# A change to a kernel

A Trainium2 kernel in raw Bass. Each change is traced through the code before it is run; then its result is given, and at the end why.

## The inputs

From the reference program:

~~~python
kernel_name = 'mk_metaformer_d4_conv_nchw256_r4_b13ede'
~~~

The reference program's inputs, by name, type and shape:

~~~text
x: float32 [4, 64, 16, 16]
L0_conv_fc_w: float32 [64, 64]
L0_conv_fc_b: float32 [64]
L0_conv_dist_w: float32 [16, 64]
L0_conv_bn_gamma: float32 [64]
L0_conv_bn_beta: float32 [64]
L0_ffn_router_w: float32 [8, 64]
L0_ffn_w1: float32 [8, 682, 64]
L0_ffn_w2: float32 [8, 64, 682]
L0_ffn_w3: float32 [8, 682, 64]
L1_conv_Wq: float32 [64, 64]
L1_conv_Wk: float32 [16, 64]
L1_conv_Wv: float32 [16, 64]
L1_conv_gamma_q: float32 [64]
L1_conv_beta_q: float32 [64]
L1_conv_gamma_v: float32 [16]
L1_conv_beta_v: float32 [16]
L1_conv_pos_w: float32 [16, 1, 7, 7]
L1_conv_pos_b: float32 [16]
L1_ffn_Wr: float32 [64, 8]
L1_ffn_br: float32 [8]
L1_ffn_W1: float32 [8, 64, 128]
L1_ffn_b1: float32 [8, 128]
L1_ffn_W2: float32 [8, 128, 64]
L1_ffn_b2: float32 [8, 64]
L1_ffn_gamma: float32 [64]
L1_ffn_beta: float32 [64]
L2_conv_w_qkv: float32 [384, 64, 3, 3]
L2_conv_head_scale: float32 [8]
L2_conv_w_out: float32 [64, 128, 1, 1]
L2_conv_gamma: float32 [64]
L2_conv_beta: float32 [64]
L2_ffn_gate_w: float32 [64, 8]
L2_ffn_gate_b: float32 [8]
L2_ffn_w1: float32 [8, 64, 256]
L2_ffn_b1: float32 [8, 256]
L2_ffn_w2: float32 [8, 256, 64]
L2_ffn_b2: float32 [8, 64]
L3_conv_w_l: float32 [32, 64, 3, 3]
L3_conv_s_l: float32 [32]
L3_conv_o_l: float32 [32]
L3_conv_w_r: float32 [32, 64, 3, 3]
L3_conv_s_r: float32 [32]
L3_conv_o_r: float32 [32]
L3_conv_w_t: float32 [32, 64, 3, 3]
L3_conv_s_t: float32 [32]
L3_conv_o_t: float32 [32]
L3_conv_w_b: float32 [32, 64, 3, 3]
L3_conv_s_b: float32 [32]
L3_conv_o_b: float32 [32]
L3_conv_w2: float32 [64, 32, 3, 3]
L3_conv_s2: float32 [64]
L3_conv_o2: float32 [64]
L3_conv_w1: float32 [64, 64, 1, 1]
L3_conv_s1: float32 [64]
L3_conv_o1: float32 [64]
L3_ffn_W_gat: float32 [64, 16]
L3_ffn_att_src: float32 [4, 4]
L3_ffn_att_dst: float32 [4, 4]
L3_ffn_b_gat: float32 [16]
L3_ffn_ln_gamma: float32 [16]
L3_ffn_ln_beta: float32 [16]
L3_ffn_W1: float32 [4, 64, 128]
L3_ffn_b1: float32 [4, 128]
L3_ffn_W2: float32 [4, 128, 64]
L3_ffn_b2: float32 [4, 64]
L3_ffn_edge_index: int32 [2, 262144]
~~~

## The kernel

This version passes the check below. Parts that the changes do not touch are left out, as marked.

~~~python
from contextlib import ExitStack
import numpy as np
import concourse.bass as bass
from concourse import mybir
F32 = mybir.dt.float32
F32R = mybir.dt.float32r
F16 = mybir.dt.float16
I32 = mybir.dt.int32
ALU = mybir.AluOpType
ACT = mybir.ActivationFunctionType
AX = mybir.AxisListType
P = 128
C = 64
B, HH, WW = 4, 16, 16
N = HH * WW
T = B * N
NB = T // P
HALF = 512
BIG = 1.0e30
class Chain:
    def __init__(self, sem):
        self.sem, self.n, self.base = sem, 0, 0
    def __call__(self, eng, ins):
        ins.then_inc(self.sem, 1)
        self.n += 1
        eng.wait_ge(self.sem, self.n + self.base)
    def go_on(self, ins):
        ins.then_inc(self.sem, 1)
        self.n += 1
    def before_last(self, eng):
        eng.wait_ge(self.sem, self.n + self.base - 1)
class Shared:
    def __init__(self, nc, ctx):
        self.nc, self.ctx, self.sems, self.norms, self.backs, self.pads = nc, ctx, {}, 0, 0, 0
        self.dve_step = Chain(self.sem("dve_step"))
        self.act_step = Chain(self.sem("act_step"))
        sb = lambda name, shape: ctx.enter_context(nc.sbuf_tensor(name, shape, F32))
        self.X = sb("X", [P, NB, C])
        self.Xn = sb("Xn", [P, NB, C])
        self.sq = sb("sq", [P, NB, C])
        self.moments = sb("moments", [P, NB, 8])
        self.stat = sb("stat", [P, 4, NB])
        self.XT = sb("XT", [C + 1, T])
        self.Y = sb("Y", [C, T])
        self.Y2 = sb("Y2", [P, HALF])
        self.ident = sb("ident", [P, P])
        self.PS = ctx.enter_context(nc.psum_tensor("PS", [P, 8, HALF], F32))
    def sem(self, name):
        if name not in self.sems:
            self.sems[name] = self.nc.alloc_semaphore(name)
        return self.sems[name]
    def retire(self):
        kept = ("dve_step", "act_step", "norm_", "y_", "padded_zero", "early_", "l3k_")
        done = [n for n in self.sems if not n.startswith(kept)]
        self.nc.clear_and_free_semaphores([self.sems.pop(n) for n in done])
# ... lines 56 to 58 left out
def norm_vector(v, m, eps):
    k = m.norms + 1
    do = lambda ins: m.dve_step(v, ins)
    var, dev, rdev = (m.stat[:, j, :] for j in range(1, 4))
# ... lines 63 to 69 left out
    v.tensor_scalar(var.unsqueeze(2), m.moments[:, :, 7:8], eps, None, ALU.add).then_inc(m.sem("norm_var"), 1)
    do(v.tensor_tensor(m.Xn[:], m.X[:], m.moments[:, :, 6:7].broadcast_to(full), ALU.subtract))
    v.wait_ge(m.sem("norm_dev"), k)
# ... lines 73 to 91 stand in the diff
    for j in range(NB):
        last = t.transpose(m.PS[0:C, j // 4, (j % 4) * P:(j % 4 + 1) * P], m.Xn[:, j, :], m.ident[:])
        if j % 4 == 3:
            last.then_inc(m.sem("norm_turned"), 1)
    t.wait_ge(m.sem("norm_xt"), 2 * k)
def back_tensor(t, m, stacked=False):
    t.wait_ge(m.sem("y_ready"), m.backs + 1)
    if stacked:
        for j in range(NB // 2):
            last = t.transpose(m.PS[:, 7, j * P:(j + 1) * P], m.Y2[:, j * P:(j + 1) * P], m.ident[:])
    else:
        for j in range(NB):
            last = t.transpose(m.PS[:, 7, j * C:(j + 1) * C], m.Y[:, j * P:(j + 1) * P], m.ident[0:C, 0:C])
# ... lines 105 to 110 left out
def back_vector(v, m, stacked=False):
    y, view = turned_result(m, stacked)
    v.wait_ge(m.sem("y_turned"), m.backs + 1)
    m.dve_step(v, v.tensor_tensor(view(m.X), view(m.X), y, ALU.add))
def batch_stats_vector(v, m, rows, src, stats, agg, eps, gamma, beta, scale, shift, tag):
    do = lambda ins: m.dve_step(v, ins)
    for j, s in enumerate(src):
        do(v.bn_stats(stats[0:rows, j, :], s))
    do(v.bn_aggr(agg[0:rows, 0:2], stats[0:rows, 0:len(src), :]))
# ... lines 120 to 122 left out
    do(v.tensor_tensor(scale, gamma, agg[0:rows, 4:5], ALU.mult))
    do(v.tensor_tensor(agg[0:rows, 5:6], agg[0:rows, 0:1], scale, ALU.mult))
    v.tensor_tensor(shift, beta, agg[0:rows, 5:6], ALU.subtract).then_inc(m.sem(tag + "_affine"), 1)
    v.wait_ge(m.sem(tag + "_affine"), 1)
def batch_stats_scalar(a, m, rows, agg, tag):
    a.wait_ge(m.sem(tag + "_var"), 1)
    a.activation(agg[0:rows, 3:4], agg[0:rows, 2:3], ACT.Sqrt).then_inc(m.sem(tag + "_dev"), 1)
# ... lines 130 to 152 left out
def load_stage(nc, m, w):
    with ExitStack() as ctx:
# ... lines 155 to 158 left out
        def _(sp):
            sp.dma_start(m.ident[:], w["ident"]).then_inc(loaded, 16)
            sp.dma_start(xc[:].rearrange("c (b n) -> c b n", b=B), w["x"]).then_inc(loaded, 16)
            sp.dma_start(m.XT[C:C + 1, :], w["ones"]).then_inc(loaded, 16)
# ... lines 163 to 191 left out
EMB, NEAR = 16, 24
FAR2 = float(np.nextafter(np.float32(100.0), np.float32(200.0)))
DIST_ROWS = 64 + EMB
def l0_conv_stage(nc, m, w, ew):
    k = m.norms + 1
    with ExitStack() as ctx:
        sb = lambda name, shape: ctx.enter_context(nc.sbuf_tensor("l0c_" + name, shape, F32))
        dist_w, fc_w, bn = sb("dist_w", [C, EMB]), sb("fc_w", [C + 1, C]), sb("bn", [C, 2])
# ... lines 200 to 210 left out
        S = lambda name: m.sem("l0c_" + name)
# ... lines 212 to 214 left out
        def _(sp):
            sp.dma_start(dist_w[:], w["l0_dist_w"]).then_inc(S("w"), 16)
            sp.dma_start(fc_w[:], w["l0_fc_w"]).then_inc(S("w"), 16)
            sp.dma_start(bn[:], w["l0_bn"]).then_inc(S("w"), 16)
# ... lines 219 to 233 left out
        def _(a):
            norm_scalar(a, m)
            a.wait_ge(S("emb"), 1)
            for h in range(2):
# ... lines 238 to 240 left out
                a.copy(right[0:EMB, half], m.PS[0:EMB, 2 + h, :]).then_inc(S("rows"), 1)
                a.mul(left[0:EMB, half], m.PS[0:EMB, 2 + h, :], 2.0).then_inc(S("rows"), 1)
                a.activation(left[32:32 + EMB, half], m.PS[0:EMB, 2 + h, :], ACT.Square).then_inc(S("rows"), 1)
                a.activation(right[64:64 + EMB, half], m.PS[0:EMB, 2 + h, :], ACT.Square).then_inc(S("rows"), 1)
            a.wait_ge(S("lin"), 1)
            a.copy(lin[:, :, 0:C], m.PS[:, 6, :].rearrange("p (n c) -> p n c", n=NB)).then_inc(S("lin_sb"), 1)
            for b in range(B):
                a.wait_ge(S("inc_turned"), b + 1)
                a.copy(incT[:, 2 * b:2 * b + 2, :], m.PS[:, 2 + b, :].rearrange("p (a n) -> p a n", a=2)).then_inc(S("incT"), 1)
            batch_stats_scalar(a, m, C, agg, "l0c_bn")
            a.wait_ge(m.sem("l0c_bn_affine"), 1)
            for h in range(2):
                part = slice(h * HALF, (h + 1) * HALF)
                a.activation(lo[:, part], m.PS[0:C, h, :], ACT.Identity, bias=aff[:, 1:2], scale=aff[:, 0:1]).then_inc(S("act"), 1)
                a.activation(sig[:, part], m.PS[0:C, h, :], ACT.Sigmoid, bias=aff[:, 1:2], scale=aff[:, 0:1]).then_inc(S("act"), 1)
        @block.tensor
        def _(t):
# ... lines 258 to 266 left out
            for b in range(B):
                img = slice(b * N, (b + 1) * N)
                for j in range(2):
                    rows = slice(b * N + j * P, b * N + (j + 1) * P)
                    dst = m.PS[:, 2 + b, j * N:(j + 1) * N]
                    last = t.matmul(dst, left[:, rows], right[:, img], start=True, stop=True)
                last.then_inc(S("dist"), 1)
            t.transpose(m.PS[:, 7, 0:P], m.ident[:], m.ident[:]).then_inc(S("eye"), 1)
# ... lines 275 to 310 left out
        def _(v):
# ... lines 312 to 316 left out
            def nearest(b):
# ... lines 318 to 320 left out
                for r in range(NEAR // 8):
                    src = near if r == 0 else work
# ... lines 323 to 329 left out
            def incidence(b):
# ... lines 331 to 334 left out
                for j in range(2):
                    d = work[:, 2 * b + j, j * P:(j + 1) * P]
                    ins = v.tensor_tensor(d, d, m.PS[:, 7, 0:P], ALU.max)
# ... lines 338 to 351 left out
            def token_means(h):
# ... lines 353 to 356 left out
                v.tensor_tensor(part, part, m.Xn[:, 4 * h:4 * h + 4, :], ALU.add).then_inc(S("mixed"), 1)
# ... lines 358 to 382 left out
HP = -(-HID // -(-HID // P))
# ... lines 384 to 386 left out
class L0Weights:
# ... lines 388 to 398 left out
    def sem(self, name):
        return self.m.sem("early_" + name)
    def load(self, sp, w):
        S, full, tail = self.sem, HT[:-1], HT[-1]
# ... lines 403 to 418 left out
    def split(self, g):
        S = self.sem
        for e in range(E0):
# ... lines 422 to 426 left out
            w2, high, low = self.w2[0:HP, e], self.w2p[0:HP, e, :, 0:C], self.w2p[0:HP, e, :, C:2 * C]
# ... lines 428 to 430 left out
            g.tensor_tensor(low, w2, high, ALU.subtract).then_inc(S("split2"), 1)
def l0_ffn_stage(nc, m, w, ew):
    with ExitStack() as ctx:
# ... lines 434 to 443 left out
        S = lambda name: m.sem("l0f_" + name)
# ... lines 445 to 479 left out
        def _(t):
# ... lines 481 to 533 left out
            t.wait_ge(m.sem("y_ready"), m.backs + 1)
# ... lines 535 to 539 left out
        def _(a):
            norm_scalar(a, m)
            a.wait_ge(m.sem("norm_xt"), 2 * m.norms + 2)
            a.copy(xs[0:C, :], m.XT[0:C, :]).then_inc(S("xs"), 1)
            a.wait_ge(m.sem("early_rw"), 32)
            a.copy(pick[:], ew.sel[:]).then_inc(S("pick"), 1)
            softmax_scalar(a, m, prob[:, :, 0:E0], "l0f", 1)
            def high(q):
# ... lines 548 to 551 left out
                a.copy(hid_hi[0:k, q % HIDS, :], hid[0:k, q % HIDS, :]).then_inc(S("hid_hi"), 1)
            def take(e, h):
# ... lines 554 to 556 left out
                a.copy(ysb[:, e % 2, h, :], m.PS[:, h, :]).then_inc(S("ysb"), 1)
# ... lines 558 to 573 left out
        def _(v):
# ... lines 575 to 605 left out
            v.tensor_tensor(fold[:], m.ident[:, 0:C], m.ident[:, C:2 * C], ALU.add).then_inc(S("fold"), 1)
            norm_vector(v, m, 1e-5)
            v.wait_ge(S("xs"), 1)
            v.tensor_tensor(xs[C:2 * C, :], m.XT[0:C, :], xs[0:C, :], ALU.subtract).then_inc(S("xs"), 1)
# ... lines 610 to 652 left out
def l1_conv_stage(nc, m, w):
    with ExitStack() as ctx:
# ... lines 655 to 671 left out
        S = lambda name: m.sem("l1c_" + name)
# ... lines 673 to 676 left out
        def _(sp):
# ... lines 678 to 683 left out
            for dst, src in ((bn6[:, 0:2, :], "l1_bnv"), (bn6[:, 2:6, :], "l1_bnq"), (bn7[:, 0, :], "l1_bnv7")):
                sp.dma_start(dst, w[src]).then_inc(S("bn"), 16)
            for dst, src in ((pos_w, "l1_pos_w"), (pos_b, "l1_pos_b"), (pick, "l1_pick")):
                sp.dma_start(dst[:], w[src]).then_inc(S("w"), 16)
            sp.wait_ge(S("vimg"), B)
            for r in range(R1):
                sp.dma_start(vrow[r * VD:(r + 1) * VD], vimg[:, :, r:r + HH, :]).then_inc(S("vrow"), 16)
        @block.gpsimd
        def _(g):
# ... lines 693 to 698 left out
            for k, (whole, high, low) in enumerate(parts):
# ... lines 700 to 704 left out
                g.tensor_tensor(low, whole, high, ALU.subtract).then_inc(S("split"), 1)
        @block.tensor
        def _(t):
# ... lines 708 to 724 left out
            for g in range(2):
                for b in range(B):
                    dst = m.PS[:, 2 + 2 * g + b // 2, (b % 2) * N:(b % 2 + 1) * N]
# ... lines 728 to 739 left out
        def _(a):
            norm_scalar(a, m)
            a.wait_ge(m.sem("norm_xt"), 2 * m.norms + 2)
            a.copy(xs[0:C, :], m.XT[0:C, :]).then_inc(S("xs"), 1)
            def take(j):
                a.wait_ge(S("proj"), j + 1)
                a.copy(proj[:, j - 1, :].rearrange("p (k f) -> p k f", k=2), m.PS[:, bank(j):bank(j) + 2, :]).then_inc(S("taken"), 1)
            def deviations(agg, tag):
                a.wait_ge(S(tag + "_var"), 1)
                a.activation(agg[:, :, 3:4], agg[:, :, 2:3], ACT.Sqrt).then_inc(S(tag + "_dev"), 1)
# ... lines 750 to 759 left out
            a.activation(junk[0:1, 0:1], m.ident[0:1, 0:1], ACT.Identity).then_inc(S("taken"), 1)
# ... lines 761 to 765 left out
            def normalise(j):
                a.activation(proj[:, j, :], proj[:, j, :], ACT.Identity, bias=aff6[:, j, 1:2], scale=aff6[:, j, 0:1]).then_inc(S("normed"), 1)
# ... lines 768 to 783 left out
        def _(v):
# ... lines 785 to 787 left out
            v.tensor_tensor(xs[C:2 * C, :], m.XT[0:C, :], xs[0:C, :], ALU.subtract).then_inc(S("xs"), 1)
            v.wait_ge(S("bn"), 48)
            def statistics(j, agg):
# ... lines 791 to 795 left out
                for h in range(2):
                    src = proj[:, j - 1, h * HALF:(h + 1) * HALF] if j else m.PS[0:rows, bank(0) + h, :]
# ... lines 798 to 800 left out
            def affine(agg, aff, bn, tag):
# ... lines 802 to 807 left out
                v.tensor_tensor(aff[:, :, 1:2], bn[:, :, 1:2], agg[:, :, 5:6], ALU.subtract).then_inc(S(tag + "_affine"), 1)
# ... lines 809 to 840 left out
def l1_ffn_stage(nc, m, w):
    with ExitStack() as ctx:
# ... lines 843 to 861 left out
        S = lambda name: m.sem("l1f_" + name)
# ... lines 863 to 866 left out
        def _(sp):
            for k in range(2):
                sp.dma_start(raw[k * C:(k + 1) * C, :, :], w["l1_w1"]).then_inc(S("raw"), 16)
            for dst, src in ((wr, "l1_wr"), (br, "l1_br"), (b1, "l1_b1"), (w2, "l1_w2"), (b2, "l1_b2"),
                             (lnw, "l1_ln"), (pickb, "pick4"), (ones, "ones4")):
                sp.dma_start(dst[:], w[src]).then_inc(S("w"), 16)
# ... lines 873 to 923 left out
        def _(a):
# ... lines 925 to 929 left out
            a.wait_ge(m.sem("norm_xt"), 2 * m.norms + 2)
            a.copy(xs[0:C, :], m.XT[0:C, :]).then_inc(S("xs"), 1)
# ... lines 932 to 936 left out
            a.copy(gateT[:], m.PS[0:E1, 4, 0:B]).then_inc(S("gateT"), 1)
# ... lines 938 to 946 left out
            a.activation(m.stat[:, 2, :], m.stat[:, 1, :], ACT.Sqrt).then_inc(S("dev"), 1)
        @block.vector
        def _(v):
# ... lines 950 to 952 left out
            v.wait_ge(m.sem("norm_xt"), 2 * m.norms + 2)
            do(v.tensor_reduce(mean[:], m.XT[0:C, :].rearrange("c (b n) -> c b n", b=B), AX.X, ALU.add))
            v.tensor_scalar(mean[:], mean[:], 1.0 / N, None, ALU.mult).then_inc(S("mean"), 1)
            v.wait_ge(S("xs"), 1)
            v.tensor_tensor(xs[C:2 * C, :], m.XT[0:C, :], xs[0:C, :], ALU.subtract).then_inc(S("xs"), 1)
# ... lines 958 to 980 left out
            for b in range(B):
                ins = v.tensor_tensor(w2g[:, b], w2[:], over(gateW[:, b, :], [F1, E1, C]), ALU.mult)
                ins.then_inc(S("w2g"), 1) if b == B - 1 else do(ins)
            v.wait_ge(m.sem("y_turned"), m.backs + 1)
# ... lines 985 to 1000 left out
    m.norms += 1
    m.backs += 1
HEADS2, D2 = 8, 16
INNER2 = HEADS2 * D2
PADH, PADW = HH + 2, WW + 2
TAPS = [(dy, dx) for dy in range(3) for dx in range(3)]
PAIRS = [(dy, dx) for dy in (0, 2) for dx in range(3)]
QUAD = 32
def l2_conv_stage(nc, m, w):
    with ExitStack() as ctx:
        sb = lambda name, shape, dt=F32: ctx.enter_context(nc.sbuf_tensor("l2c_" + name, shape, dt))
        wqkv, wo, bn = sb("wqkv", [P, len(PAIRS), 3, P]), sb("wo", [P, 2, C]), sb("bn", [P, 2])
        hs, parity = sb("hs", [P, HEADS2]), sb("parity", [P, 2])
        same = sb("same", [P, 2, P])
        dis = sb("dis", [P, 2 * N])
        far = sb("far", [P, HEADS2, 2 * N])
        pb = sb("pb", [P, HEADS2, 2 * N])
        ones, smooth = sb("ones", [P, QUAD]), sb("smooth", [P, 1])
        rz = sb("rz", [P, 2, N])
        xp = sb("xp", [P, B, PADH, PADW])
        q, q2, k2 = sb("q", [P, T]), sb("q2", [P, T]), sb("k2", [P, T])
        kz = sb("kz", [P, 2, T])
        vc, vt = sb("vc", [P, T]), sb("vt", [P, NB, HEADS2, QUAD])
        row, sign = sb("row", [P, 4]), sb("sign", [P, 2, 2])
        root, root_hi, root_b = sb("root", [P, 2, T]), sb("root_hi", [P, 2, T], F32R), sb("root_b", [P, 2, T])
        norms = [sb("kn", [P, 2, T], F32R), sb("qn", [P, 2, T], F32R)]
        R, W = 4, 2
        den, wgt, att = sb("den", [P, R, 2, 2 * N]), sb("wgt", [P, W, 2, 2 * N]), sb("att", [P, R, 2, 2 * N])
        o = sb("o", [P, 2, T])
        stats, agg, aff = sb("stats", [P, 2, 6]), sb("agg", [P, 8]), sb("aff", [P, 2])
        S = lambda name: m.sem("l2c_" + name)
        nw = 6 + 16
        quads = [(p, b) for p in range(2) for b in range(B)]
        n = 2 * len(quads)
# ... lines 1035 to 1046 stand in the diff
                    rows = slice(QUAD * r, QUAD * (r + 1))
                    sp.dma_start(same[:, p, rows], w["head"][:, g, 0:QUAD]).then_inc(S("w"), 16)
                    sp.dma_start(wo[rows, p, :], w["l2_wo"][QUAD * (g % 4):QUAD * (g % 4 + 1), g // 4, :]).then_inc(S("w"), 16)
        @block.gpsimd
        def _(g_):
            g_.memset(xp[:], 0.0).then_inc(m.sem("padded_zero"), 1)
            g_.wait_ge(m.sem("padded_zero"), m.pads + 1)
            g_.memset(vt[:], 0.0).then_inc(S("vt_zero"), 1)
            g_.wait_ge(S("vt_zero"), 1)
            g_.wait_ge(S("far"), HEADS2)
            for u in range(n):
                g_.wait_ge(S("log"), u + 1)
# ... lines 1059 to 1067 stand in the diff
                                    start=(j == 0), stop=(j == len(PAIRS) - 1))
                last.then_inc(S("conv"), 1)
            def norm_rows(c):
                x, p = roots[c]
# ... lines 1072 to 1082 stand in the diff
                r, p = g // 2, g % 2
                for j in range(2):
# ... lines 1085 to 1107 stand in the diff
                        at = b * N + z * P
                        last = t.matmul(m.PS[:, 4 + r % 2, z * N:(z + 1) * N], norms[0][rows, p, at:at + P], norms[1][rows, p, b * N:(b + 1) * N],
                                        start=True, stop=True, tile_position=(QUAD * r, 0))
                last.then_inc(S("den"), 1)
            def scores(k):
                p, b = quads[k]
# ... lines 1114 to 1122 stand in the diff
                        at = b * N + z * P
                        last = t.matmul(m.PS[:, r, z * N:(z + 1) * N], kz[rows, p, at:at + P], q[rows, b * N:(b + 1) * N],
                                        start=True, stop=True, tile_position=(QUAD * r, 0))
                last.then_inc(S("scores"), 1)
# ... lines 1127 to 1132 stand in the diff
                    for r in range(4):
                        last = t.matmul(m.PS[QUAD * r:QUAD * (r + 1), 6 + k % 2, 0:N], vt[:, 2 * b + z, head_of(r, p), :],
# ... lines 1135 to 1146 stand in the diff
                if 2 * k + 3 < n:
                    sums(2 * k + 3)
                if k:
                    values(k - 1)
                if 2 * k + 4 < n:
                    sums(2 * k + 4)
# ... lines 1153 to 1155 left out
                t.wait_ge(S("o"), len(quads) - 2 + 2 * h)
                for p in range(2):
                    last = t.matmul(m.PS[0:C, 4 + h, :], wo[:, p, :], o[:, p, h * HALF:(h + 1) * HALF], start=(p == 0), stop=(p == 1))
                last.then_inc(S("out"), 1)
# ... lines 1160 to 1166 stand in the diff
            for g in range(HEADS2):
# ... lines 1168 to 1176 stand in the diff
                a.wait_ge(S("sums"), c + 1)
                if c >= 2:
                    a.wait_ge(S("norms"), c - 1)
# ... lines 1180 to 1189 stand in the diff
                a.wait_ge(S("den"), u + 1)
                if u >= R:
                    a.wait_ge(S("wgt"), u - R + 1)
                a.activation(den[:, u % R], m.PS[:, 4:6, :], ACT.Ln, bias=smooth[:, 0:1]).then_inc(S("log"), 1)
# ... lines 1194 to 1206 left out
            for h in range(2):
                ins = a.activation(m.Y[:, h * HALF:(h + 1) * HALF], m.PS[0:C, 4 + h, :], ACT.Relu, bias=aff[0:C, 1:2], scale=aff[0:C, 0:1])
                ins.then_inc(m.sem("y_ready"), 1) if h else m.act_step(a, ins)
        @block.vector
        def _(v):
            do = lambda ins: m.dve_step(v, ins)
            v.memset(ones[:], 1.0).then_inc(S("ones"), 1)
# ... lines 1214 to 1219 stand in the diff
            do(v.tensor_scalar(hs[:], hs[:], 0.4 - 0.003, 0.003, ALU.mult, ALU.add))
            do(v.tensor_tensor(hs[:], hs[:], hs[:], ALU.mult))
            do(v.tensor_scalar(hs[:], hs[:], -2.0, None, ALU.mult))
            do(v.reciprocal(hs[:], hs[:]))
            for g in range(HEADS2):
                v.tensor_scalar(far[:, g], dis[:], hs[:, g:g + 1], None, ALU.mult).then_inc(S("far"), 1)
            for x in range(2):
                high = (row[:, 0:2], row[:, 0:3:2])[x]
                low = (row[:, 2:4], row[:, 1:4:2])[x]
                do(v.tensor_tensor(sign[:, x, 1:2], low[:, 0:1], low[:, 1:2], ALU.add))
# ... lines 1230 to 1232 left out
            v.reciprocal(rz[:].rearrange("p z n -> p (z n)"), m.PS[:, 5, :]).then_inc(S("rz"), 1)
            def split_rows(c):
                x, p = roots[c]
                v.wait_ge(S("root"), c + 1)
                if c >= 2:
                    v.wait_ge(S("norms"), c - 1)
                do(v.tensor_scalar(root_b[:, c % 2, :], root[:, c % 2, :], sign[:, x, 1:2], None, ALU.mult))
                v.wait_ge(S("root_hi"), c + 1)
# ... lines 1241 to 1259 stand in the diff
                v.wait_ge(S("scores"), k + 1)
                if k >= 2:
                    v.wait_ge(S("values"), k - 1)
                v.tensor_tensor(att[:, u % R], wgt[:, u % W], m.PS[:, 2 * a:2 * a + 2, :], ALU.mult).then_inc(S("att"), 1)
            def result(k):
                p, b = quads[k]
                v.wait_ge(S("values"), k + 1)
                v.tensor_tensor(o[:, p, b * N:(b + 1) * N], m.PS[:, 6 + k % 2, 0:N], rz[:, p, :], ALU.mult).then_inc(S("o"), 1)
# ... lines 1268 to 1274 left out
            batch_stats_vector(v, m, C, [m.PS[0:C, 4, :], m.PS[0:C, 5, :]], stats, agg, 1e-5,
                               bn[0:C, 0:1], bn[0:C, 1:2], aff[0:C, 0:1], aff[0:C, 1:2], "l2c_bn")
            back_vector(v, m)
    m.norms += 1
    m.backs += 1
    m.pads += 1
E2, F2 = 8, 256
CAP2 = float(-(-T * 5 // (4 * E2)))
FLT_MAX = float(np.finfo(np.float32).max)
def l2_ffn_stage(nc, m, w, codes):
    with ExitStack() as ctx:
        sb = lambda name, shape, dt=F32: ctx.enter_context(nc.sbuf_tensor("l2f_" + name, shape, dt))
# ... lines 1287 to 1298 left out
        S = lambda name: m.sem("l2f_" + name)
# ... lines 1300 to 1305 left out
        def _(sp):
            for r in range(2):
                sp.dma_start(raw[r * C:(r + 1) * C, :, :], w["l2_w1"]).then_inc(S("raw"), 16)
            for dst, src in ((gw, "l2_gw"), (b1, "l2_b1"), (w2, "l2_w2"), (b2, "l2_b2")):
                sp.dma_start(dst[:], w[src]).then_inc(S("w"), 16)
# ... lines 1311 to 1321 left out
        def _(t):
            norm_tensor(t, m)
            t.wait_ge(S("w"), 64)
            for j in range(NB):
                last = t.matmul(m.PS[:, 0, j * E2:(j + 1) * E2], m.XT[:, j * P:(j + 1) * P], gw[:], start=True, stop=True)
# ... lines 1327 to 1369 left out
        def _(a):
            norm_scalar(a, m)
            a.wait_ge(m.sem("norm_xt"), 2 * m.norms + 2)
            a.copy(xs[0:C, :], m.XT[0:C, :]).then_inc(S("xs"), 1)
            softmax_scalar(a, m, prob[:, :, 0:E2], "l2f", 1)
            a.wait_ge(S("w"), 64)
            for q, (e, h, j) in enumerate(steps):
# ... lines 1377 to 1380 left out
                if q == 12:
                    a.wait_ge(S("oh_turned"), 1)
                    a.wait_ge(S("keptT"), 1)
                    a.copy(ohT[:].rearrange("e (k f) -> e k f", k=2), m.PS[0:E2, 0:2, :]).then_inc(S("ohT"), 1)
        @block.vector
        def _(v):
            do = lambda ins: m.dve_step(v, ins)
            norm_vector(v, m, 1e-5)
            v.wait_ge(m.sem("norm_xt"), 2 * m.norms + 2)
            v.wait_ge(S("xs"), 1)
            v.tensor_tensor(xs[C:2 * C, :], m.XT[0:C, :], xs[0:C, :], ALU.subtract).then_inc(S("xs"), 1)
# ... lines 1392 to 1451 left out
class Codes:
# ... lines 1453 to 1470 left out
    def sem(self, name):
        return self.m.sem("l3k_" + name)
# ... lines 1473 to 1476 left out
        S, do, go, edge, code, key = self.sem, lambda ins: self.m.dve_step(v, ins), self.m.dve_step.go_on, self.edge, self.code, self.key
# ... lines 1478 to 1501 left out
    def digits_vector(self, v):
        do, flat = lambda ins: self.m.dve_step(v, ins), self.ends[:].rearrange("p r g k -> p (r g k)")
# ... lines 1504 to 1511 left out
    def hist_tensor(self, t):
        t.wait_ge(self.sem("hot"), 2 * FINE)
        every = SLOTS // SHARE
        high, low = (self.hot[:, x].rearrange("p d n -> p (d n)") for x in range(2))
# ... lines 1516 to 1518 left out
    def first_vector(self, v):
        S, do, go, m = self.sem, lambda ins: self.m.dve_step(v, ins), self.m.dve_step.go_on, self.m
# ... lines 1521 to 1527 left out
        flat = self.rest[:].rearrange("p g k -> p (g k)")
# ... lines 1529 to 1545 left out
    def most_tensor(self, t):
        S, m = self.sem, self.m
# ... lines 1548 to 1552 left out
        t.transpose(m.PS[0:1, 7, 0:P], self.most[:, 0:1], m.ident[:])
        t.transpose(m.PS[0:1, 7, P:2 * P], self.most[:, 1:2], m.ident[:]).then_inc(S("most_turned"), 1)
    def rounds_vector(self, v):
        S, do, m, top, rounds = self.sem, lambda ins: self.m.dve_step(v, ins), self.m, self.top, self.rounds
# ... lines 1557 to 1564 left out
def l3_conv(nc, m, w, codes):
    with ExitStack() as ctx:
# ... lines 1567 to 1569 left out
        xp, pp = sb("xp", [P, B, PADH, PADW]), sb("pp", [P, B, PADH, PADW])
# ... lines 1571 to 1573 left out
        S = lambda name: m.sem("l3c_" + name)
        nw = 6
        block = ctx.enter_context(nc.Block())
        def order(buf, br, b0, nb):
            s = buf[MID * br:MID * (br + 1), b0 * N:(b0 + nb) * N]
            if br < 2:
                s = s.rearrange("p (b h w) -> p b h w", b=nb, h=HH)
                return s[:, :, :, ::-1] if br == 0 else s
            s = s.rearrange("p (b w h) -> p b h w", b=nb, w=WW)
            return s[:, :, ::-1, :] if br == 2 else s
        @block.sync
        def _(sp):
            for dst, src in ((w4, "l3_w4"), (w2, "l3_w2"), (w1, "l3_w1"), (so4, "l3_so4"), (so, "l3_so"), (keep, "keep")):
                sp.dma_start(dst[:], w[src]).then_inc(S("w"), 16)
        @block.gpsimd
        def _(g):
            g.memset(xp[:], 0.0).then_inc(m.sem("padded_zero"), 1)
            g.wait_ge(m.sem("padded_zero"), m.pads + 1)
# ... lines 1592 to 1599 stand in the diff
            for h in range(2):
                for j, (dy, dx) in enumerate(PAIRS):
                    last = t.matmul(m.PS[:, 2 + h, :], w4[:, j, :], xp[:, 2 * h:2 * h + 2, dy:dy + HH, dx:dx + WW],
# ... lines 1603 to 1606 left out
            for j, (dy, dx) in enumerate(TAPS):
                for h in range(2):
                    last = t.matmul(m.PS[0:C, h, :], w2[:, j, :], pp[:, 2 * h:2 * h + 2, dy:dy + HH, dx:dx + WW], start=(j == 0), stop=(j == 8))
            last.then_inc(S("x1"), 1)
# ... lines 1611 to 1617 stand in the diff
                for br in range(4):
                    r = slice(MID * br, MID * (br + 1))
                    for b in range(2):
                        a.activation(order(seq, br, 2 * h + b, 1).rearrange("p b h w -> p (b h) w"),
                                     m.PS[r, 2 + h, b * N:(b + 1) * N].rearrange("p (h w) -> p h w", h=HH),
                                     ACT.Relu, bias=so4[r, 1:2], scale=so4[r, 0:1]).then_inc(S("seq"), 1)
            for h in range(2):
                a.activation(x2[:, h * HALF:(h + 1) * HALF], m.PS[0:C, 4 + h, :], ACT.Identity, bias=so[:, 3:4], scale=so[:, 2:3]).then_inc(S("x2"), 1)
            a.wait_ge(S("x1"), 1)
            for h in range(2):
                a.activation(m.Y[:, h * HALF:(h + 1) * HALF], m.PS[0:C, h, :], ACT.Identity, bias=so[:, 1:2], scale=so[:, 0:1]).then_inc(S("x2"), 1)
        @block.vector
# ... lines 1630 to 1635 stand in the diff
            do(v.tensor_tensor_scan(top[:], keep[:], seq[:], 0.0, ALU.mult, ALU.max))
            v.wait_ge(S("pp_zero"), 1)
            for br in range(4):
                r = slice(MID * br, MID * (br + 1))
                for b in range(B):
                    ins = v.tensor_copy(pp[r, b, 1:1 + HH, 1:1 + WW], order(top, br, b, 1).rearrange("p b h w -> p (b h) w"))
# ... lines 1642 to 1647 left out
    m.norms += 1
    m.backs += 1
    m.pads += 1
def l3_edges(nc, m, w, codes, count, countT, wg, vecs):
    with ExitStack() as ctx:
# ... lines 1653 to 1657 left out
        S = lambda name: m.sem("l3e_" + name)
        block = ctx.enter_context(nc.Block())
        @block.sync
        def _(sp):
            sp.dma_start(iota[:], w["iota"]).then_inc(S("w"), 16)
            for dst, src in ((wg, "l3_wg"), (vecs, "l3_vecs")):
                sp.dma_start(dst[:], w[src]).then_inc(m.sem("l3f_w"), 16)
        @block.vector
        def _(v):
# ... lines 1667 to 1669 left out
            v.tensor_copy(ident16[:], m.ident[:]).then_inc(S("const"), 1)
# ... lines 1671 to 1760 left out
        def _(a):
# ... lines 1762 to 1764 left out
            def take(s):
                a.wait_ge(S("segment"), s + 1)
                for k in range(KB):
                    for h in range(2):
                        a.copy(count[:, KB * s + k, h * HALF:(h + 1) * HALF], m.PS[:, 2 * KB * (s % AGO) + 2 * k + h, :]).then_inc(S("count"), 1)
            for s in range(SEGS):
                a.activation(away[:, 0, 0:1], ident16[:, 0:1], ACT.Abs).then_inc(S(f"away{s}"), 1)
                with a.Fori(0, R) as i:
                    a.wait_ge(S(f"draw{s}"), 6 * i + 5)
                    a.wait_ge(S(f"away{s}"), 2 * i + 1)
                    for g in range(2):
# ... lines 1776 to 1780 left out
                        a.activation(hot_t[:, 4 * g:4 * g + 4, :], away[:, 4 * g:4 * g + 4, :], ACT.Relu, bias=unit[:], scale=-1.0).then_inc(S(f"hot_t{s}"), 1)
# ... lines 1782 to 1786 left out
            for q in range(0, 2 * NB, 2):
                a.wait_ge(S("turned"), q + 1)
                a.copy(countT[:, q % NB, (q // NB) * HALF:(q // NB + 1) * HALF], m.PS[:, q % 8, :]).then_inc(S("countT_even"), 1)
# ... lines 1790 to 1806 left out
def l3_attend(nc, m, w, ctx, codes, count, countT, wg, vecs):
# ... lines 1808 to 1819 left out
    low, neg = sb("low", [P, NB, HEADS3]), sb("neg", [P, NB, HEADS3])
# ... lines 1821 to 1830 left out
    S = lambda name: m.sem("l3f_" + name)
# ... lines 1832 to 1840 left out
    def _(sp):
        sp.dma_start(ring[0:16, 0, :], w["pick16"]).then_inc(S("picks"), 16)
        sp.dma_start(ring[0:8, 1, 0:HALF], w["pick8"]).then_inc(S("picks"), 16)
        for dst, src in ((w1[:], w["l3_fw1"]), (b1[:], w["l3_fb1"]), (w2[:], w["l3_fw2"]), (b2[:], w["l3_fb2"].unsqueeze(0))):
            sp.dma_start(dst, src).then_inc(S("experts_w"), 16)
    @block.tensor
    def _(t):
# ... lines 1848 to 1863 left out
        for q, (h, e) in enumerate(steps):
            if q >= 4:
                t.wait_ge(S("gelu"), q - 3)
            t.matmul(m.PS[:, q % 4, :], w1[:, e, :], m.XT[0:C, h * HALF:(h + 1) * HALF], start=True, stop=True).then_inc(S("up"), 1)
# ... lines 1868 to 1905 left out
        last.then_inc(S("sums"), 1)
# ... lines 1907 to 1911 left out
    def _(a):
        a.wait_ge(S("picks"), 32)
        a.copy(pick16[:].rearrange("r e p -> r (e p)"), ring[0:16, 0, :]).then_inc(S("pick"), 1)
        a.copy(pick8[:].rearrange("r e p -> r (e p)"), ring[0:8, 1, 0:HALF]).then_inc(S("pick"), 1)
        a.wait_ge(S("ad_turned"), 1)
        a.copy(adT[:].rearrange("e (k f) -> e k f", k=2), m.PS[0:16, 2:4, :]).then_inc(S("adT"), 1)
        for q in range(16):
            z, h, f = q // 8, (q // 2) % 4, q % 2
            a.wait_ge(S("wide_ps"), q + 1)
            dst = srcw if z == 0 else plain
            a.copy(dst[:, h, f * HALF:(f + 1) * HALF], m.PS[:, 6 + q % 2, :]).then_inc(S("wide"), 1)
# ... lines 1923 to 1927 left out
        a.copy(adT[0:8, :].rearrange("e (k f) -> e k f", k=2), m.PS[0:8, 6:8, :]).then_inc(S("topT"), 1)
# ... lines 1929 to 1932 left out
        def exp(i, u):
            a.wait_ge(S("smaller"), RING3 * i + (u + 1))
            a.activation(buffer(u), buffer(u), ACT.Exp, scale=-1.0).then_inc(S("exp"), 1)
# ... lines 1936 to 1945 left out
        a.wait_ge(S("sums"), 1)
        for f in range(2):
            a.copy(aggT[:, f * HALF:(f + 1) * HALF], m.PS[:, f, :]).then_inc(S("aggT"), 1)
        a.wait_ge(S("var"), 1)
        a.activation(m.stat[:, 2, :], m.stat[:, 1, :], ACT.Sqrt).then_inc(S("dev"), 1)
# ... lines 1951 to 2003 left out
        def turn(i, u, last=False):
# ... lines 2005 to 2077 left out
        for low in range(2):
# ... lines 2079 to 2081 left out
def layout(i):
# ... lines 2083 to 2132 left out
    w["l2_bn"] = np.tile(np.stack([a["L2_conv_gamma"], a["L2_conv_beta"]], 1), (2, 1))
# ... lines 2134 to 2173 left out
~~~

## The check

Each version is built for the chip and then run in the instruction-level simulator with its race detector on. The run must end, and the outputs must be finite and agree with the reference within bounds. A version can fail by a data race, a semaphore race, a deadlock, NaN or inf, wrong values, a read of memory that it has not written, or a refusal by the build. The simulator fills memory that was never written with NaN and refuses most reads of bytes that still belong to an earlier tile.

## Change 1, to the kernel above

~~~diff
--- before.py
+++ after.py
@@ -73,19 +73,44 @@
     do(v.reciprocal(rdev, dev))
     v.tensor_tensor(m.Xn[:], m.Xn[:], over(rdev, full), ALU.mult).then_inc(m.sem("norm_out"), 1)
     v.wait_ge(m.sem("norm_out"), k)
-def norm_scalar(a, m, padded=None):
+def norm_scalar(a, m):
     k = m.norms + 1
     a.wait_ge(m.sem("norm_var"), k)
     a.activation(m.stat[:, 2, :], m.stat[:, 1, :], ACT.Sqrt).then_inc(m.sem("norm_dev"), 1)
     for h in range(2):
         a.wait_ge(m.sem("norm_turned"), 2 * (k - 1) + h + 1)
         a.copy(m.XT[0:C, h * HALF:(h + 1) * HALF], m.PS[0:C, h, :]).then_inc(m.sem("norm_xt"), 1)
-    if padded is not None:
-        a.wait_ge(m.sem("padded_zero"), m.pads + 1)
+def image_copy(eng, m, padded, b, low):
+    src = m.PS[0:C, b // 2, (b % 2) * N:(b % 2 + 1) * N].rearrange("c (h w) -> c h w", h=HH)
+    dst = padded[low * C:(low + 1) * C, b, 1 - low:1 - low + HH, 1:1 + WW]
+    return eng.copy(dst, src) if b < 2 else eng.tensor_copy(dst, src)
+def images_scalar(a, m, padded):
+    k = m.norms + 1
+    a.wait_ge(m.sem("norm_var"), k)
+    a.activation(m.stat[:, 2, :], m.stat[:, 1, :], ACT.Sqrt).then_inc(m.sem("norm_dev"), 1)
+    a.wait_ge(m.sem("padded_zero"), m.pads + 1)
+    a.wait_ge(m.sem("norm_turned"), 2 * (k - 1) + 1)
+    for b in range(2):
         for low in range(2):
-            for b in range(B):
-                src = m.PS[0:C, b // 2, (b % 2) * N:(b % 2 + 1) * N].rearrange("c (h w) -> c h w", h=HH)
-                a.copy(padded[low * C:(low + 1) * C, b, 1 - low:1 - low + HH, 1:1 + WW], src).then_inc(m.sem("norm_pad"), 1)
+            image_copy(a, m, padded, b, low).then_inc(m.sem("norm_first"), 1)
+    a.copy(m.XT[0:C, 0:HALF], m.PS[0:C, 0, :]).then_inc(m.sem("norm_xt"), 1)
+def images_vector(v, m, padded):
+    k = m.norms + 1
+    v.wait_ge(m.sem("padded_zero"), m.pads + 1)
+    v.wait_ge(m.sem("norm_turned"), 2 * (k - 1) + 2)
+    for b in range(2, B):
+        for low in range(2):
+            image_copy(v, m, padded, b, low).then_inc(m.sem("norm_second"), 1)
+    v.tensor_copy(m.XT[0:C, HALF:T], m.PS[0:C, 1, :]).then_inc(m.sem("norm_xt"), 1)
+def images_tensor(t, m):
+    k = m.norms + 1
+    t.wait_ge(m.sem("norm_out"), k)
+    for j in range(NB):
+        last = t.transpose(m.PS[0:C, j // 4, (j % 4) * P:(j % 4 + 1) * P], m.Xn[:, j, :], m.ident[:])
+        if j % 4 == 3:
+            last.then_inc(m.sem("norm_turned"), 1)
+def image_wait(t, m, h):
+    t.wait_ge(m.sem("norm_second" if h else "norm_first"), B * (m.pads + 1))
 def norm_tensor(t, m):
     k = m.norms + 1
     t.wait_ge(m.sem("norm_out"), k)
@@ -1035,12 +1060,15 @@
         head_of = lambda r, p: 2 * r + p
         heads = lambda x, u: x[:, head_of(2 * (u % 2), quads[u // 2][0]):head_of(2 * (u % 2) + 1, quads[u // 2][0]) + 1:2, :]
         roots = [(x, p) for x in range(2) for p in range(2)]
-        root_bank = lambda c: (6, 0)[c % 2]
+        root_bank = lambda c: (6, 4)[c % 2]
         block = ctx.enter_context(nc.Block())
         @block.sync
         def _(sp):
-            for dst, src in ((hs, "l2_hs"), (dis, "dis"), (parity, "parity"), (wqkv, "l2_wqkv"), (bn, "l2_bn")):
-                sp.dma_start(dst[:], w[src]).then_inc(S("w_first" if src in ("l2_hs", "dis", "parity") else "w"), 16)
+            for z in (1, 0, 2):
+                sp.dma_start(wqkv[:, :, z, :], w["l2_wqkv"][:, :, z, :]).then_inc(S(f"w_conv{z}"), 16)
+            for dst, src in ((hs, "l2_hs"), (dis, "dis"), (parity, "parity")):
+                sp.dma_start(dst[:], w[src]).then_inc(S("w_first"), 16)
+            sp.dma_start(bn[:], w["l2_bn"]).then_inc(S("w"), 16)
             for p in range(2):
                 for r in range(4):
                     g = head_of(r, p)
@@ -1059,9 +1087,7 @@
                 g_.tensor_tensor(den[:, u % R], heads(far, u), den[:, u % R], ALU.subtract).then_inc(S("exponent"), 1)
         @block.tensor
         def _(t):
-            norm_tensor(t, m)
-            t.wait_ge(m.sem("norm_pad"), 2 * B * (m.pads + 1))
-            t.wait_ge(S("w"), 16 * (2 + 16))
+            images_tensor(t, m)
             def conv(z, h, bank):
                 for j, (dy, dx) in enumerate(PAIRS):
                     last = t.matmul(m.PS[:, bank, :], wqkv[:, j, z, :], xp[:, 2 * h:2 * h + 2, dy:dy + HH, dx:dx + WW],
@@ -1072,11 +1098,16 @@
                 t.wait_ge(S("squares"), x + 1)
                 if c >= 2:
                     t.wait_ge(S("root"), c - 1)
+                if c == 1:
+                    t.wait_ge(S("rz"), 1)
                 for h in range(2):
                     last = t.matmul(m.PS[:, root_bank(c) + h, :], same[:, p, :], (k2, q2)[x][:, h * HALF:(h + 1) * HALF], start=True, stop=True)
                 last.then_inc(S("sums"), 1)
-            conv(1, 0, 0)
-            conv(1, 1, 1)
+            for h in range(2):
+                image_wait(t, m, h)
+                t.wait_ge(S("w_conv1"), 16)
+                conv(1, h, 2 + h)
+            t.wait_ge(m.sem("norm_xt"), 2 * (m.norms + 1))
             t.wait_ge(S("pb"), HEADS2)
             t.wait_ge(S("ones"), 1)
             for g in range(HEADS2):
@@ -1085,23 +1116,25 @@
                     last = t.matmul(m.PS[QUAD * r:QUAD * (r + 1), 5, p * N:(p + 1) * N], ones[:], pb[:, g, j * N:(j + 1) * N],
                                     start=(j == 0), stop=(j == 1), tile_position=(0, QUAD * r))
             last.then_inc(S("z"), 1)
-            conv(0, 0, 2)
+            t.wait_ge(S("w"), 16 * (1 + 16))
             norm_rows(0)
-            conv(0, 1, 3)
+            t.wait_ge(S("w_conv0"), 16)
+            conv(0, 0, 0)
+            norm_rows(1)
+            conv(0, 1, 1)
+            norm_rows(2)
             t.wait_ge(S("k_done"), 2)
-            norm_rows(1)
-            conv(2, 0, 4)
-            norm_rows(2)
-            t.wait_ge(S("rz"), 1)
-            conv(2, 1, 5)
+            t.wait_ge(S("w_conv2"), 16)
+            conv(2, 0, 2)
             norm_rows(3)
+            conv(2, 1, 3)
             def sums(u):
                 p, b = quads[u // 2]
                 t.wait_ge(S("norms"), 3 + p)
                 if u:
                     t.wait_ge(S("log"), u)
                 else:
-                    t.wait_ge(S("vc"), 1)
+                    t.wait_ge(S("root"), 4)
                 for z in range(2):
                     for r in (2 * (u % 2), 2 * (u % 2) + 1):
                         rows = slice(QUAD * r, QUAD * r + 4)
@@ -1114,9 +1147,8 @@
                 if k:
                     t.wait_ge(S("att"), 2 * k)
                 else:
-                    t.wait_ge(S("vt"), 2)
+                    t.wait_ge(S("vc"), 1)
                     t.wait_ge(S("q_done"), 1)
-                    t.wait_ge(S("root"), 4)
                 for z in range(2):
                     for r in range(4):
                         rows = slice(QUAD * r, QUAD * (r + 1))
@@ -1127,6 +1159,7 @@
             def values(k):
                 p, b = quads[k]
                 t.wait_ge(S("att"), 2 * k + 2)
+                t.wait_ge(S("vt"), 2)
                 if k >= 2:
                     t.wait_ge(S("o"), k - 1)
                 for z in range(2):
@@ -1135,12 +1168,12 @@
                                         att[:, (2 * k + r // 2) % R, r % 2, z * N:(z + 1) * N],
                                         start=(z == 0), stop=(z == 1), tile_position=(0, QUAD * r))
                 last.then_inc(S("values"), 1)
+            sums(0)
             t.wait_ge(S("vc"), 1)
-            t.wait_ge(S("q_done"), 1)
             for j in range(NB):
-                last = t.transpose(m.PS[:, 2 + j // 4, (j % 4) * P:(j % 4 + 1) * P], vc[:, j * P:(j + 1) * P], m.ident[:])
+                last = t.transpose(m.PS[:, 6 + j // 4, (j % 4) * P:(j % 4 + 1) * P], vc[:, j * P:(j + 1) * P], m.ident[:])
             last.then_inc(S("v_turned"), 1)
-            for u in range(3):
+            for u in range(1, 3):
                 sums(u)
             for k in range(len(quads)):
                 scores(k)
@@ -1160,7 +1193,7 @@
             back_tensor(t, m)
         @block.scalar
         def _(a):
-            norm_scalar(a, m, xp)
+            images_scalar(a, m, xp)
             a.wait_ge(S("w_first"), 48)
             a.activation(hs[:], hs[:], ACT.Exp, scale=-1.0).then_inc(S("minus_exp"), 1)
             a.wait_ge(S("far"), HEADS2)
@@ -1168,9 +1201,9 @@
                 a.activation(pb[:, g], far[:, g], ACT.Exp).then_inc(S("pb"), 1)
             flat = lambda x: x.rearrange("p (k f) -> p k f", k=2)
             a.wait_ge(S("conv"), 2)
-            a.activation(flat(k2[:]), m.PS[:, 0:2, :], ACT.Square).then_inc(S("squares"), 1)
+            a.activation(flat(k2[:]), m.PS[:, 2:4, :], ACT.Square).then_inc(S("squares"), 1)
             for p in range(2):
-                a.activation(flat(kz[:, p, :]), m.PS[:, 0:2, :], ACT.Copy, scale=parity[:, p:p + 1]).then_inc(S("k_done"), 1)
+                a.activation(flat(kz[:, p, :]), m.PS[:, 2:4, :], ACT.Copy, scale=parity[:, p:p + 1]).then_inc(S("k_done"), 1)
             a.wait_ge(S("ones"), 2)
             def root_of(c):
                 x, p = roots[c]
@@ -1180,10 +1213,11 @@
                 a.activation(flat(root[:, c % 2, :]), m.PS[:, root_bank(c):root_bank(c) + 2, :], ACT.Sqrt, bias=smooth[:, 0:1]).then_inc(S("root"), 1)
                 a.wait_ge(S("root"), c + 1)
                 a.copy(root_hi[:, c % 2, :], root[:, c % 2, :]).then_inc(S("root_hi"), 1)
-            root_of(0)
+            for c in range(2):
+                root_of(c)
             a.wait_ge(S("conv"), 4)
-            a.activation(flat(q2[:]), m.PS[:, 2:4, :], ACT.Square).then_inc(S("squares"), 1)
-            for c in range(1, 4):
+            a.activation(flat(q2[:]), m.PS[:, 0:2, :], ACT.Square).then_inc(S("squares"), 1)
+            for c in range(2, 4):
                 root_of(c)
             a.preload_act_table_set("natural_log_exp_and_others")
             def log(u):
@@ -1214,6 +1248,7 @@
             v.memset(smooth[:], 1e-4).then_inc(S("ones"), 1)
             do(v.tensor_reduce(row[:], m.ident[:].rearrange("p (r j) -> p j r", r=4)[:, 0:4, :], AX.X, ALU.add))
             norm_vector(v, m, 1e-6)
+            images_vector(v, m, xp)
             v.wait_ge(S("minus_exp"), 1)
             do(v.tensor_scalar(hs[:], hs[:], 1.0, None, ALU.add))
             do(v.reciprocal(hs[:], hs[:]))
@@ -1241,19 +1276,19 @@
                 v.scalar_tensor_tensor(out=norms[x][:, p, :], in0=root_hi[:, c % 2, :], scalar=sign[:, x, 0:1], in1=root_b[:, c % 2, :],
                                        op0=ALU.mult, op1=ALU.add).then_inc(S("norms"), 1)
             flat = lambda x: x.rearrange("p (k f) -> p k f", k=2)
-            split_rows(0)
+            for c in range(2):
+                split_rows(c)
             v.wait_ge(S("conv"), 4)
             v.wait_ge(S("squares"), 2)
-            v.tensor_copy(flat(q[:]), m.PS[:, 2:4, :]).then_inc(S("q_done"), 1)
-            for c in range(1, 3):
+            v.tensor_copy(flat(q[:]), m.PS[:, 0:2, :]).then_inc(S("q_done"), 1)
+            for c in range(2, 4):
                 split_rows(c)
             v.wait_ge(S("conv"), 6)
-            v.tensor_copy(flat(vc[:]), m.PS[:, 4:6, :]).then_inc(S("vc"), 1)
-            split_rows(3)
+            v.tensor_copy(flat(vc[:]), m.PS[:, 2:4, :]).then_inc(S("vc"), 1)
             v.wait_ge(S("v_turned"), 1)
             v.wait_ge(S("vt_zero"), 1)
             for h in range(2):
-                v.tensor_copy(vt[:, 4 * h:4 * h + 4, :, 0:D2], m.PS[:, 2 + h, :].rearrange("p (z g d) -> p z g d", z=4, g=HEADS2)).then_inc(S("vt"), 1)
+                v.tensor_copy(vt[:, 4 * h:4 * h + 4, :, 0:D2], m.PS[:, 6 + h, :].rearrange("p (z g d) -> p z g d", z=4, g=HEADS2)).then_inc(S("vt"), 1)
             def attention(u):
                 k, a = u // 2, u % 2
                 v.wait_ge(S("wgt"), u + 1)
@@ -1592,8 +1627,10 @@
             g.memset(pp[:], 0.0).then_inc(S("pp_zero"), 1)
         @block.tensor
         def _(t):
-            norm_tensor(t, m)
-            t.wait_ge(m.sem("norm_pad"), 2 * B * (m.pads + 1))
+            images_tensor(t, m)
+            t.wait_ge(m.sem("norm_xt"), 2 * (m.norms + 1))
+            for h in range(2):
+                image_wait(t, m, h)
             t.wait_ge(S("w"), 16 * nw)
             for h in range(2):
                 t.matmul(m.PS[0:C, 4 + h, :], w1[:], m.XT[0:C, h * HALF:(h + 1) * HALF], start=True, stop=True)
@@ -1611,7 +1648,7 @@
             back_tensor(t, m)
         @block.scalar
         def _(a):
-            norm_scalar(a, m, xp)
+            images_scalar(a, m, xp)
             a.wait_ge(S("w"), 16 * nw)
             for h in range(2):
                 a.wait_ge(S("branch"), h + 1)
@@ -1630,6 +1667,7 @@
         def _(v):
             do = lambda ins: m.dve_step(v, ins)
             norm_vector(v, m, 1e-6)
+            images_vector(v, m, xp)
             codes.first_vector(v)
             v.wait_ge(S("w"), 16 * nw)
             v.wait_ge(S("seq"), 16)
~~~

### Trace

1. Hunks in order.
 - `norm_scalar` loses its padded branch. New `image_copy`, `images_scalar`, `images_vector`, `images_tensor`, `image_wait` touch PS banks 0 and 1, `xp`, `XT`, and the semaphores `norm_first`, `norm_second`, `norm_xt`.
 - l2 setup: `root_bank` becomes (6, 4). `wqkv` loads in three DMAs on `w_conv0..2`; `bn` stays on `w`.
 - l2 tensor: K goes to banks 2-3, Q to 0-1, V to 2-3, the V transposes to 6-7. Waits on `rz`, `root`, `vc`, `vt` move.
 - l2 scalar: source banks swap, and `root_of(1)` comes before the Q square.
 - l2 vector: `images_vector` is added, split order changes, source banks swap.
 - l3: `images_*` replace the padded path.

2. Do both engines see finished transposes? `images_tensor` writes j=0..3 to bank 0, then increments `norm_turned`; j=4..7 go to bank 1, then the second increment. Scalar waits `2 * (k - 1) + 1` and reads bank `b // 2` = 0 for b=0,1. Vector waits `2 * (k - 1) + 2` and reads bank 1 for b=2,3. While scalar reads bank 0, TensorE writes only bank 1. The Trainium skill's PSUM page puts the collision at one bank and quadrant, so these differ. Closed.

3. Operands of `image_copy`. The vector path takes `tensor_copy` with one PSUM input [64,16,16] and an SBUF destination at partition 0 or 64; both are legal VectorE operands. Rows are `1 - low` to `1 - low + 16`, at most 17 of 18; columns 1..16 of 18. Both engines wait `padded_zero` at `m.pads + 1` before writing, so the memset is ordered. Scalar writes images 0,1 and vector 2,3, which are disjoint bytes. `XT` halves 0:512 and 512:1024 are also disjoint.

4. Counts. `norm_first` gets 2*2=4 increments per stage, the wait is `B * (m.pads + 1)` = 4 in l2 and 8 in l3; `norm_second` is the same. Both start with `norm_`, which `retire` keeps. `norm_xt` still gains 2 per norm, one now from each engine. Can one engine's increment satisfy a wait alone? Printed waits all ask for the full even total (`2 * (m.norms + 1)`, `2 * m.norms + 2`), so both increments are always required. No ambiguous wait.

5. K convolution. `conv(1, 0, 2)` reads `xp[:, 0:2, ...]` after `norm_first`; `conv(1, 1, 3)` reads images 2,3 after `norm_second`. Weights: plane 1 is waited with `w_conv1` 16, one DMA on that semaphore. `conv(0, ...)` waits `w_conv0`, `conv(2, ...)` waits `w_conv2`. Destination banks 2 and 3 are not those read by the image copies. Closed.

6. The `w` total: `bn` plus 2*4*2=16 gives 17 DMAs, 272; the wait is `16 * (1 + 16)` = 272, placed before `norm_rows(0)`, the first read of `same`. `wo` is read later on the same queue. `w_first` has three DMAs, 48. The leftover `nw = 6 + 16` = 22 did not equal the old 18 either, so it cannot have been the count of a satisfiable wait on `w`. Any wait on `w` in left-out lines cannot be examined.

7. Does `conv(0, 0, 0)` overwrite bank 0 early? Before it the queue passed both `image_wait`s and `norm_xt` at 2k, the latter carried by the last bank reader on each engine. Banks 0 and 1 are free.

8. Bank 5. The z matmuls write it, `rz` reads it. `norm_rows(1)` now uses banks 4-5 and has `if c == 1: t.wait_ge(S("rz"), 1)`. `norm_rows(3)` rewrites 4-5 after `root` 2, which marks that `root_of(1)` has read them. `norm_rows(2)` rewrites 6-7 after `root` 1. `sums(0)` writes 4-5 after `root` 4, after `root_of(3)`. Closed.

9. Banks 2-3. Their K readers are the k2 square and two `kz` activations; tensor waits `k_done` 2 before `conv(2, 0, 2)`. V is then read by vector under `conv` 6, and `scores(0)` waits `vc` 1 before writing banks 0..3. Banks 0-1 are read by scalar (q2) and vector (q): vector waits `squares` 2 so those reads do not overlap; tensor has `squares` 2 from `norm_rows(2)` and waits `q_done` in `scores(0)`. The removed `root` wait there protected banks no longer holding row sums.

10. Banks 6-7. V transposes write `6 + j // 4`, four 128-column blocks each. Last reader was `root_of(2)`, covered by `root` 4 in `sums(0)`, issued earlier. Vector copies them to `vt` and increments twice; `values` waits `vt` 2 before writing `6 + k % 2`. This also protects the read of `vt`.

11. Progress, by hand. Vector: norm, images, then `minus_exp`; scalar reaches that after its image copies and `w_first`. Vector produces `far` 8, scalar `pb` 8, tensor z, vector `rz`. The line waiting for z before the reciprocal is in 1230-1232, left out and untouched. Scalar: `conv` 2, k2, kz, `root_of(0)`, `root_of(1)`. Tensor `norm_rows(1)` needs `rz` and `squares` 1, neither dependent on Q. Then conv 4, `squares` 2, `norm_rows(2)`, `k_done`, `norm_rows(3)` with `root` 2. No cycle.

12. The splits: `root_of(2)` waits `norms` 1 and `root_of(3)` waits `norms` 2; vector does splits 0 and 1 before q, so these arrive. Vector split 2 needs `root` 3, split 3 needs `root` 4, then `conv` 6 and `vc`. `sums(0)` needs `norms` 3 (c=0,1,2; p=0 uses c=0 and 2) and `root` 4. It does not need `vc`. Scalar then takes `log(0)` from `den` 1. Tensor next waits `vc`, transposes, and vector's `v_turned` wait is met. `sums(1)` waits `log` 1. `vt_zero` precedes gpsimd's waits on `far` and `log`. Every wait is fed.

13. Buffer reuse: `root[:, c % 2]` for c=0 and 1 are different slots, so running both in a row needs no new wait; c=2,3 keep theirs. The semaphores `conv` (2,4,6) match K,Q,V order in scalar and vector.

14. l3: `images_tensor` is followed by `norm_xt` 2k and both image waits before any matmul. The x1 matmuls later overwrite banks 0 and 1, whose image readers are therefore done. `images_vector` precedes `codes.first_vector` and depends on gpsimd's first memset and tensor's transposes, both independent of vector's later work.

15. Weighing: no fault found. The riskiest new access is `norm_rows(1)` writing bank 5 beside vector's reciprocal, closed by `t.wait_ge(S("rz"), 1)`; next is V's transposes into 6-7, closed by `t.wait_ge(S("root"), 4)`. Residual doubt is confined to left-out lines. The forecast is a pass.

Verdict before the run: it passes the check (chance of passing: 87 in 100).

### Result

The version passed the check. It also gave the right result on a Trainium2 chip.

## Why change 1 passed

A near version deadlocked:

~~~text
DeadlockException: Deadlock detected!
simulate(): machine quiescent with 18 timeline(s) still parked — deadlock:
  core 0 I-5676: parked on SemWait { wait: SyncWait { sync_type: semaphore, id: 119, ant_name: Some("norm_pad"), wait_mode: sem_ge_imm, wait_value: Some(16), wait_reg: None }, receive_overhead_ns: 12 }
  core 0 I-5746: parked on SemWait { wait: SyncWait { sync_type: semaphore, id: 126, ant_name: Some("l3c_branch"), wait_mode: sem_ge_imm, wait_value: Some(1), wait_reg: None }, receive_overhead_ns: 8 }
[cut]
~~~

From that version to this one (the hunks that bear on the fault; 3 others are left out):

~~~diff
--- before.py
+++ after.py
@@ -81,10 +81,4 @@
         a.wait_ge(m.sem("norm_turned"), 2 * (k - 1) + h + 1)
         a.copy(m.XT[0:C, h * HALF:(h + 1) * HALF], m.PS[0:C, h, :]).then_inc(m.sem("norm_xt"), 1)
-    if padded is not None:
-        a.wait_ge(m.sem("padded_zero"), m.pads + 1)
-        for low in range(2):
-            for b in range(B):
-                src = m.PS[0:C, b // 2, (b % 2) * N:(b % 2 + 1) * N].rearrange("c (h w) -> c h w", h=HH)
-                a.copy(padded[low * C:(low + 1) * C, b, 1 - low:1 - low + HH, 1:1 + WW], src).then_inc(m.sem("norm_pad"), 1)
 def image_copy(eng, m, padded, b, low):
     src = m.PS[0:C, b // 2, (b % 2) * N:(b % 2 + 1) * N].rearrange("c (h w) -> c h w", h=HH)
@@ -117,5 +111,5 @@
             last.then_inc(m.sem("norm_turned"), 1)
 def image_wait(t, m, h):
-    t.wait_ge(m.sem("norm_second" if h else "norm_first"), B * (m.pads_split + 1))
+    t.wait_ge(m.sem("norm_second" if h else "norm_first"), B * (m.pads + 1))
 def norm_tensor(t, m):
     k = m.norms + 1
@@ -1635,6 +1628,8 @@
         @block.tensor
         def _(t):
-            norm_tensor(t, m)
-            t.wait_ge(m.sem("norm_pad"), 2 * B * (m.pads + 1))
+            images_tensor(t, m)
+            t.wait_ge(m.sem("norm_xt"), 2 * (m.norms + 1))
+            for h in range(2):
+                image_wait(t, m, h)
             t.wait_ge(S("w"), 16 * nw)
             for h in range(2):
@@ -1654,5 +1649,5 @@
         @block.scalar
         def _(a):
-            norm_scalar(a, m, xp)
+            images_scalar(a, m, xp)
             a.wait_ge(S("w"), 16 * nw)
             for h in range(2):
@@ -1673,4 +1668,5 @@
             do = lambda ins: m.dve_step(v, ins)
             norm_vector(v, m, 1e-6)
+            images_vector(v, m, xp)
             codes.first_vector(v)
             v.wait_ge(S("w"), 16 * nw)
~~~

The fragile place is the cumulative pad count shared by two stages. `image_wait` asks for `B * (m.pads + 1)`: 4 in `l2_conv_stage` and 8 in `l3_conv`, since `m.pads` is 1 by then. Each stage adds 4 to `norm_first` from scalar and 4 to `norm_second` from vector, and `retire` keeps names beginning with `norm_`. The totals are met exactly because `l3_conv` also calls `images_scalar`, `images_vector` and `images_tensor`.

In the near version the l3 stage still ran `norm_scalar(a, m, xp)` and waited `2 * B * (m.pads + 1)` on `norm_pad`. The message shows that wait parked at 16. The old padded loop in `norm_scalar` gives 2 * 4 = 8 increments per call, and l3 was its only remaining caller, so `norm_pad` could never pass 8. I-5746, parked on `l3c_branch` at 1, is likely scalar waiting for the convolution behind that wait.

The rule comes from the code: a wait scaled by a stage counter needs every counted stage to increment that semaphore. Inside l2, the bank moves are kept right by `t.wait_ge(S("rz"), 1)` before bank 5 is rewritten, and by `root` 4 before `sums(0)` and the V transposes into banks 6 and 7.

The trace in hindsight. The forecast was right. Step 4 decided it: 4 increments per stage on each of `norm_first` and `norm_second` against waits of 4 and 8, with step 14 finding the same helpers in l3. That is the balance the near version broke on `norm_pad`.

One clause of step 2 is too narrow: in l2, once `norm_first` is met, TensorE can start `conv(1, 0, 2)` in bank 2 while scalar's `XT` copy still reads bank 0, so it does not write "only bank 1"; the banks still differ, so the conclusion holds. Step 6 leaves other waits on `w` in left-out lines unexamined, and step 11 leans on the left-out z wait before the reciprocal. The passing run settles both doubts for the simulator, and the correct result on the chip is given separately.

To carry over. When a stage moves to new semaphores while another keeps the old one, recount each wait scaled by a shared stage counter against the increments of every stage that advances that counter.
